# A change to a kernel

A Trainium2 kernel in Tile. Each change is traced through the code before it is run; then its result is given, and at the end why.

## The inputs

From the reference program:

~~~python
kernel_name = 'mk_decoder_postln_d1_seqx_r4_c090d8'
~~~

The reference program's inputs, by name, type and shape:

~~~text
x: float32 [4, 512, 512]
ctx_2048: float32 [4, 64, 512]
L0_attn_Wq: float32 [512, 512]
L0_attn_Wk: float32 [512, 512]
L0_attn_Wv: float32 [512, 512]
L0_attn_Wo: float32 [512, 512]
L0_xattn_ln_w: float32 [512]
L0_xattn_ln_b: float32 [512]
L0_xattn_wq: float32 [2048, 512]
L0_xattn_wq_scale: float32 []
L0_xattn_q_in_scale: float32 [512]
L0_xattn_wqx: float32 [2048, 512]
L0_xattn_wqx_scale: float32 []
L0_xattn_qx_in_scale: float32 [512]
L0_xattn_wk: float32 [1024, 512]
L0_xattn_wk_scale: float32 []
L0_xattn_k_in_scale: float32 [512]
L0_xattn_wv: float32 [1024, 512]
L0_xattn_wv_scale: float32 []
L0_xattn_v_in_scale: float32 [512]
L0_xattn_w_kv_x: float32 [2048, 512]
L0_xattn_qln_w: float32 [128]
L0_xattn_qln_b: float32 [128]
L0_xattn_kln_w: float32 [128]
L0_xattn_kln_b: float32 [128]
L0_xattn_qxln_w: float32 [128]
L0_xattn_qxln_b: float32 [128]
L0_xattn_kxln_w: float32 [128]
L0_xattn_kxln_b: float32 [128]
L0_xattn_wproj: float32 [512, 4096]
L0_xattn_proj_w_scale: float32 []
L0_xattn_proj_in_scale: float32 []
L0_xattn_proj_smooth: float32 [4096]
L0_ffn_w_gate_up: float32 [4096, 512]
L0_ffn_w_down: float32 [512, 2048]
~~~

## The kernel

This version passes the check below. Parts that the changes do not touch are left out, as marked.

~~~python
import math
from contextlib import ExitStack
import concourse.bass as bass
import concourse.tile as tile
from concourse import mybir
from concourse._compat import with_exitstack
from concourse.masks import make_identity
F32 = mybir.dt.float32
BF16 = mybir.dt.bfloat16
I32 = mybir.dt.int32
U16 = mybir.dt.uint16
F32R = mybir.dt.float32r
AF = mybir.ActivationFunctionType
ALU = mybir.AluOpType
AX = mybir.AxisListType
PSUM = bass.MemoryType.PSUM
P = 128
B, S, C = 4, 512, 512
SC = 64
NT = B * S // P
TPB = S // P
KC = C // P
G, HPG, D = 8, 2, 128
NH = G * HPG
F = 2048
FC = F // P
EPS = 1e-5
RND = 1.5 * 2.0**23
LN_W, LN_B = 0, 4
IN_SCALE = 8
SMOOTH = 24
QLN_W, QLN_B, QXLN_W, QXLN_B, KLN_W, KLN_B, KXLN_W, KXLN_B = range(56, 64)
NPAR = 64
WQ_S, WQX_S, WK_S, WV_S, PW_S, PIN_S = range(6)
# ... lines 35 to 53 left out
):
    nc = tc.nc
    sm_scale = 1.0 / math.sqrt(D)
    GP = G // 2
    nc.scalar.preload_act_table_set("natural_log_exp_and_others")
    def pool_in(stack, name, bufs, **kw):
        return stack.enter_context(tc.tile_pool(name=name, bufs=bufs, **kw))
    L, R = dict(side="left", reuse_waits="tile"), dict(side="right", reuse_waits="tile")
    const = pool_in(ctx, "const", 1)
    small = pool_in(ctx, "small", 6)
    xres = pool_in(ctx, "xres", 2 * TPB)
    keep = pool_in(ctx, "keep", 1, space=bass.MemoryType.DRAM)
    ident = const.tile([P, P], F32, name="ident")
    make_identity(nc, ident)
    nhalf = const.tile([P, 8], F32, name="nhalf")
    nc.vector.memset(nhalf, -0.5)
    x1d = [keep.tile([P, C], F32, name=f"x1d{t}", tag=f"x1d{t}") for t in range(NT)]
    x2d = [keep.tile([P, C], F32, name=f"x2d{t}", tag=f"x2d{t}") for t in range(NT)]
    def load_x(b, src, queue=nc.gpsimd, pool=xres):
        xb = [pool.tile([P, C], F32, name="x", tag="x") for _ in range(TPB)]
        for i in range(TPB):
            queue.dma_start(xb[i], src(b * TPB + i))
        return xb
    def rstd_of(var, scale=1.0):
        n = var.shape[1]
        y = small.tile([P, n], F32, name="rstd", tag=f"rstd{n}")
        nc.gpsimd.tensor_scalar(y, var, scale, EPS, ALU.mult, ALU.add)
        nc.gpsimd.tensor_tensor(y, y, nhalf[:, :n], ALU.pow)
        return y
    def transpose4(dst, src, idn):
        for c in range(4):
            nc.tensor.transpose(dst[:, c, :], src[:, c * P : (c + 1) * P], idn)
    par_t = const.tile([P, NPAR], F32, name="par_t")
    scal_t = const.tile([P, 6], F32, name="scal_t")
    inv_t = const.tile([P, SMOOTH + 2 * NH - IN_SCALE], F32, name="inv_t")
    psc_t = const.tile([P, 1], F32, name="psc_t")
    lsc_t = const.tile([P, 16], F32, name="lsc_t")
    qp_t = const.tile([P, 4], F32, name="qp_t")
    mag_t = const.tile([P, 48], F32, name="mag_t")
    tsc_t = const.tile([P, 2], F32, name="tsc_t")
    tinv_t = const.tile([P, 2], F32, name="tinv_t")
    rest_t = const.tile([P, 4 * G], F32, name="rest_t")
    flag_t = const.tile([P, 1], I32, name="flag_t")
    nrnd = const.tile([P, 1], F32, name="nrnd")
    nc.vector.memset(nrnd, -RND)
    ones = const.tile([P, P], F32, name="ones")
    nc.vector.memset(ones, 1.0)
    ident_h = const.tile([P, P], BF16, name="ident_h")
    nc.vector.tensor_copy(ident_h, ident)
    fqp = hat = lnp = quants = ps_mm = ps_t = ps_s = None
    def open_inputs(stack, right):
        nonlocal fqp, lnp, quants
        fqp = pool_in(stack, "fqp", 1)
        lnp = pool_in(stack, "lnp", 4)
        quants = pool_in(right, "quants", 4, **R)
    inputs = ctx.enter_context(ExitStack())
    right = ctx.enter_context(ExitStack())
    open_inputs(inputs, right)
    class Later:
        def __init__(self):
            self.todo, self.slot = [], 0
        def add(self, ready, due, cost, f):
            at = sum(1 for e in self.todo if e[0] <= self.slot + due)
            self.todo.insert(at, (self.slot + due, self.slot + ready, cost, f))
        def run(self, room):
            for e in list(self.todo):
                due, ready, cost, f = e
                if ready <= self.slot and (room > 0 or due <= self.slot):
                    self.todo.remove(e)
                    room -= cost
                    f()
    later = Later()
    early = []
    def run_early():
        while early:
            early.pop(0)()
    def ln_statistics(t, i, st6, mv):
        nc.vector.bn_stats(st6[:, i, :], t)
        nc.vector.bn_aggr(mv[:, i, :], st6[:, i, :])
    def ln_tiles():
        return [small.tile([P, TPB, k], F32, name=f"x_ln{k}", tag=f"x_ln{k}", bufs=3) for k in (6, 2)]
    def ln_apply(mv, src, dst, then, due=3):
        y = rstd_of(mv[:, :, 1])
        def apply(t):
            nc.vector.tensor_scalar(
                dst[t], src[t], mv[:, t, 0:1], y[:, t : t + 1], ALU.subtract, ALU.mult
            )
            then(t)
        for t in range(TPB):
            later.add(1, due, 0.6, lambda t=t: apply(t))
    def round_later(y, dst, due):
        n = y.shape[1]
        add, ms = later.add, []
        def exponent():
            ms.append(fqp.tile([P, n], BF16, name="fq_m", bufs=2))
            nc.vector.tensor_scalar(
                ms[0].bitcast(U16), y.bitcast(U16), 0x7F80, None, ALU.bitwise_and)
# ... lines 151 to 157 left out
    class Inputs:
        def __init__(self, b, xb=None, then=lambda t: None):
            xb = xb or load_x(b, lambda t: x1d[t], nc.sync)
            xbs[b] = xb
            self.qa = qas[b] = {}
            self.lns = [None] * KC
            self.xh = xh = [hat.tile([P, C], F32, name="xh", tag="hat") for _ in range(TPB)]
            ln = ln_tiles()
            for i in range(TPB):
                later.add(1, 2, 0.9, lambda i=i: ln_statistics(xb[i], i, *ln))
            later.add(1, 2, 0.0, lambda: ln_apply(ln[1], xb, xh, then))
        def turn(self, c):
            pt = ps_t.tile([P, 4, P], F32, name="pt", tag="pt")
            for i in range(TPB):
                nc.tensor.transpose(pt[:, i, :], self.xh[i][:, c * P : (c + 1) * P], ident)
            def copy():
                ln = self.lns[c] = lnp.tile([P, S], F32, name="lnT")
                nc.scalar.activation(
                    ln, pt.rearrange("p i s -> p (i s)"), AF.Identity,
                    scale=par_t[:, LN_W + c : LN_W + c + 1], bias=par_t[:, LN_B + c : LN_B + c + 1],
                )
            early.append(copy)
        def quantise(self, w, c0, due=1):
            def begin():
                if c0 == 0:
                    self.qa[w] = quants.tile([P, KC, S], F32R, name="qa", tag="qa")
                y = fqp.tile([P, 2 * S], BF16, name="fq_y", bufs=4)
                for j in range(2):
                    col = 4 * w + c0 + j
                    nc.scalar.activation(
                        y[:, j * S : (j + 1) * S], self.lns[c0 + j], AF.Copy,
                        scale=inv_t[:, col : col + 1],
                    )
                round_later(y, self.qa[w][:, c0 : c0 + 2, :].rearrange("p c s -> p (c s)"), due)
            early.append(begin)
    wl_d = {
        (gp, w, c): keep.tile([P, 2, C], F32, name="wl_d", tag=f"wl{gp}_{w}_{c}")
        for gp in range(GP) for w in range(3) for c in range(KC)
    }
    wb_d = [keep.tile([P, 8, C], BF16, name="wb_d", tag=f"wb{gp}") for gp in range(GP)]
    kx_d = {(pr, g): keep.tile([P, P], F32, name="kx_d", tag=f"kx{pr}_{g}") for pr in range(2) for g in range(G)}
    vx_d = {(pr, g): keep.tile([P, D], F32, name="vx_d", tag=f"vx{pr}_{g}") for pr in range(2) for g in range(G)}
    left = ExitStack()
    wA = pool_in(left, "wA", 1, **L)
    actA = pool_in(left, "actA", 4, **L)
    xA = pool_in(left, "xA", TPB, **L)
    hat = pool_in(left, "xh", TPB, **L)
    psA = pool_in(left, "psA", 6, space=PSUM)
    psAt = pool_in(left, "psAt", 2, space=PSUM)
    prep_stack = ExitStack()
    prep = pool_in(prep_stack, "prep", 2, **R)
    w_q, w_k, w_vT, w_o = (wA.tile([P, KC, C], F32, name=n, tag=n) for n in ("wq1", "wk1", "wvT", "wo1"))
    nc.gpsimd.dma_start(par_t, par)
    nc.gpsimd.dma_start(scal_t, scal.broadcast_to([P, 6]))
    def derive_params():
        nc.vector.reciprocal(inv_t, par_t[:, IN_SCALE : SMOOTH + 2 * NH])
        nc.vector.tensor_tensor(
            psc_t, scal_t[:, PIN_S : PIN_S + 1], scal_t[:, PW_S : PW_S + 1], ALU.mult
        )
        for w in range(4):
            nc.vector.tensor_scalar(
                lsc_t[:, 4 * w : 4 * w + 4], par_t[:, IN_SCALE + 4 * w : IN_SCALE + 4 * w + 4],
                scal_t[:, w : w + 1], None, ALU.mult,
            )
        nc.vector.tensor_scalar(qp_t, par_t[:, QLN_W : QXLN_B + 1], sm_scale, None, ALU.mult)
    def act(name):
        return actA.tile([P, 4, C], F32, name=name, tag="act")
    def product(lhs, rhs, n=C):
        ps = psA.tile([P, C], F32, name="psA_", tag="psA")
        for c in range(4):
            nc.tensor.matmul(ps[:, :n], lhsT=lhs(c), rhs=rhs(c), start=(c == 0), stop=(c == 3))
        return ps[:, :n]
    class Feature:
        def __init__(self, b):
            self.b = b
            self.xb = load_x(b, lambda t: x[t * P : (t + 1) * P, :], nc.sync, xA if b == 2 else xres)
        def gram(self):
            self.g = act("gram")
            for r in range(KC):
                yield lambda: product(
                    lambda i: self.xb[i][:, r * P : (r + 1) * P], lambda i: self.xb[i][:, r * P :],
                    C - r * P,
                ), lambda ps: nc.scalar.copy(self.g[:, r, r * P :], ps)
        def gram_by_rows(self):
            self.g = act("gram")
            def products():
                ps = [psA.tile([P, C], F32, name="psA_", tag="psA") for _ in range(KC)]
                for i in range(TPB):
                    for r in range(KC):
                        nc.tensor.matmul(
                            ps[r][:, : C - r * P], lhsT=self.xb[i][:, r * P : (r + 1) * P],
                            rhs=self.xb[i][:, r * P :], start=(i == 0), stop=(i == TPB - 1),
                        )
                return ps
            def copies(ps):
                for r in range(KC):
                    nc.scalar.copy(self.g[:, r, r * P :], ps[r][:, : C - r * P])
            yield products, copies
        def mirror(self, r, at_once=False):
            pt = ps_t.tile([P, 4, P], F32, name="ptA", tag="pt")
            for c in range(r):
                nc.tensor.transpose(pt[:, c, :], self.g[:, c, r * P : (r + 1) * P], ident)
            def copy():
                nc.vector.tensor_copy(
                    self.g[:, r, : r * P], pt[:, :r, :].rearrange("p c s -> p (c s)")
                )
            if at_once:
                copy()
            else:
                early.append(copy)
        def turn(self, i):
            if i == 0:
                self.xT = act("xT")
            turn_rows(self.xb[i], self.xT, i)
        def chain(self, name, lhs, rhs):
            dst = act(name)
            setattr(self, name, dst)
            for f in range(KC)[:: -1 if name == "h" else 1]:
                yield lambda: product(
                    lambda e: lhs[:, e, f * P : (f + 1) * P], lambda e: rhs[:, e, :]
                ), lambda ps: nc.scalar.copy(dst[:, f, :], ps)
        def scores(self):
            self.a = act("a1")
            def softmax(e, ps):
                nm = small.tile([P, 1], F32, name="nm")
                rs = small.tile([P, 1], F32, name="rsum")
                a = self.a[:, e, :]
                nc.vector.tensor_reduce(nm, ps, AX.X, ALU.max)
                nc.vector.tensor_scalar(nm, nm, -0.25, None, ALU.mult)
                nc.scalar.activation(a, ps, AF.Exp, bias=nm, scale=0.25, accum_out=rs)
                def quotients():
                    nc.vector.reciprocal(rs, rs)
                    nc.gpsimd.tensor_scalar(a, a, rs, 1.0, ALU.mult, ALU.mult)
                early.append(quotients)
# ... lines 292 to 295 left out
        def output(self):
            ln, due = ln_tiles(), 2 if self.b + 1 < B else 26
            def add(i, ps):
                nc.vector.tensor_tensor(self.xb[i], ps, self.xb[i], ALU.add)
                later.add(0, due, 0.9, lambda: ln_statistics(self.xb[i], i, *ln))
                if i == TPB - 1:
                    later.add(0, due, 0.0, lambda: ln_apply(ln[1], self.xb, self.xb, store, due + 1))
            def store(i):
                nc.sync.dma_start(x1d[self.b * TPB + i], self.xb[i])
                if i == TPB - 1 and self.b == 0:
                    later.add(0, 1, 0.0, first_inputs)
            for i in range(TPB):
# ... lines 308 to 310 left out
    def turn_rows(src, dst, i):
        pt = ps_t.tile([P, 4, P], F32, name="ptA", tag="pt")
        transpose4(pt, src, ident)
        early.append(lambda: nc.vector.tensor_copy(dst[:, :, i * P : (i + 1) * P], pt))
    def first_inputs():
        done = []
        def then(t):
            done.append(t)
            if len(done) == TPB:
                steps.extend(lambda c=c: new.turn(c) for c in range(KC))
                for w in (2, 3, 0, 1):
                    for c in (0, 2):
                        steps.extend((lambda w=w, c=c: new.quantise(w, c), lambda: None))
        new = Inputs(0, fa[0].xb, then)
    def prepare_linear(gp, w, c):
        gs = slice(2 * gp, 2 * gp + 2)
        r = prep.tile([P, 4, D], F32, name="wr", bufs=WR)
        if w < 2:
            src = wqkv[gs, :, c, QX0 * w : QX0 * w + 256].rearrange("g p n -> p g n")
            nc.sync.dma_start(r.rearrange("p (g h) d -> p g (h d)", g=2), src)
        else:
            for j in range(2):
                src = wqkv[gs, :, c, K0 + j * D : K0 + (j + 1) * D]
                nc.sync.dma_start(r[:, 2 * j : 2 * j + 2, :], src.rearrange("g p n -> p g n"))
        m = 4 if w < 2 else 2
        def center():
            mean = small.tile([P, m], F32, name="w_mean", tag=f"w_mean{m}")
            nc.vector.tensor_reduce(mean, r[:, :m, :], AX.X, ALU.add)
            nc.vector.scalar_tensor_tensor(
                r[:, :m, :], mean.unsqueeze(2).broadcast_to([P, m, D]), -1.0 / D, r[:, :m, :],
                ALU.mult, ALU.add,
            )
            early.append(first)
        def parts():
            for j, n, k in ((0, 4, w),) if w < 2 else ((0, 2, 2), (2, 2, 3)):
                yield (
                    slice(j * D, (j + n) * D), r[:, j : j + n, :].rearrange("p h d -> p (h d)"),
                    lsc_t[:, 4 * k + c : 4 * k + c + 1],
                )
        def first():
            d = prep.tile([P, 2, C], F32R, name="wd", bufs=3)
            for cols, src, scale in parts():
                nc.scalar.activation(d[:, 0, cols], src, AF.Copy, scale=scale)
            later.add(0, 3, 0.7, lambda: second(d))
        def second(d):
            for cols, src, scale in parts():
                nc.vector.scalar_tensor_tensor(
                    d[:, 1, cols], src, scale, d[:, 0, cols].bitcast(F32), ALU.mult, ALU.subtract
                )
            nc.sync.dma_start(wl_d[gp, w, c], d.bitcast(F32))
            finished()
        later.add(LAG, LAG + 4, 1.3, center)
    def prepare_proj(g, j):
        r = prep.tile([P, C], F32, name="wr", bufs=WR)
        nc.sync.dma_start(r, wproj[g, :, j, :])
        def convert():
            d = prep.tile([P, C], BF16, name="wb")
            nc.scalar.copy(d, r)
            nc.sync.dma_start(wb_d[g // 2][:, 4 * (g % 2) + j, :], d)
            nc.gpsimd.tensor_tensor(r, r, d, ALU.subtract)
            later.add(1, 2, 0.0, rest)
        def rest():
            nc.scalar.activation(r, r, AF.Abs, accum_out=rest_t[:, 4 * g + j : 4 * g + j + 1])
            finished()
        later.add(LAG, LAG + 2, 0.0, convert)
    def ternary_mean(w, n, j, i, at):
        r = prep.tile([P, C], F32, name="wr", bufs=WR)
        nc.sync.dma_start(r, w[j, :, i * C : (i + 1) * C])
        def add_up():
            nc.scalar.activation(r, r, AF.Abs, accum_out=mag_t[:, at : at + 1])
            finished()
        later.add(LAG, LAG + 2, 0.0, add_up)
    LAG, WR = 4, 10
    under_way = [0]
    def finished():
        under_way[0] -= 1
    wkv = []
    def load_context(g):
        wkv.append(prep.tile([P, KC, 2 * D], F32, name="wkv"))
        nc.gpsimd.dma_start(wkv[-1], wkvx[g])
    def context(*gs):
        def products(g):
            w = wkv.pop(0)
            pss = [psA.tile([P, C], F32, name="psA_", tag="psA") for _ in range(2)]
            for pr, ps in enumerate(pss):
                for c in range(KC):
                    nc.tensor.matmul(
                        ps[:, : 2 * D], lhsT=ctT[pr][:, c, :], rhs=w[:, c, :],
                        start=(c == 0), stop=(c == KC - 1),
                    )
            if g + 2 < G:
                load_context(g + 2)
            return pss
        def copies(g, pss):
            for pr, ps in enumerate(pss):
                st6 = small.tile([P, 6], F32, name="kx_st")
                mv = small.tile([P, 2], F32, name="kx_mv")
                nc.vector.bn_stats(st6, ps[:, :D])
                nc.vector.bn_aggr(mv, st6)
                kv = prep.tile([P, 2, D], F32, name="kv", bufs=4)
                nc.vector.tensor_copy(kv[:, 1, :], ps[:, D : 2 * D])
                nc.sync.dma_start(vx_d[pr, g], kv[:, 1, :])
                later.add(1, 1, 0.4, lambda pr=pr, ps=ps, mv=mv, kv=kv, y=rstd_of(mv[:, 1:2]): normalise(
                    pr, g, ps, mv, kv, y))
        def normalise(pr, g, ps, mv, kv, y):
            nc.vector.tensor_scalar(kv[:, 0, :], ps[:, :D], mv[:, 0:1], y, ALU.subtract, ALU.mult)
            turned.append((pr, g, kv))
# ... lines 418 to 420 left out
    def turn_context():
        pt = ps_t.tile([P, 4, P], F32, name="ptA", tag="pt")
        todo = turned[:]
        turned.clear()
        for j, (pr, g, kv) in enumerate(todo):
            nc.tensor.transpose(pt[:, j, :], kv[:, 0, :], ident)
        def copy():
            kT = prep.tile([P, 4, P], F32, name="kxT", bufs=1)
            n = len(todo)
            nc.scalar.activation(
                kT[:, :n, :], pt[:, :n, :], AF.Identity,
                scale=par_t[:, KXLN_W : KXLN_W + 1], bias=par_t[:, KXLN_B : KXLN_B + 1],
            )
            for j, (pr, g, kv) in enumerate(todo):
                nc.sync.dma_start(kx_d[pr, g], kT[:, j, :])
        early.append(copy)
# ... lines 437 to 445 left out
    def begin(jobs):
        if jobs:
            under_way[0] += 1
            jobs.pop(0)()
    def run(part, extra=(), own=0.0):
        extra = list(extra)
        for multiply, take in part:
            run_early()
            ps = multiply()
            later.run(3.0 - own - 0.6 * bool(extra))
            if later.slot > 3 and own < 1.0:
                begin(side_jobs)
                if later.slot % 2:
                    begin(sums)
            if extra:
                extra.pop(0)()
            elif steps and own < 0.85:
                steps.pop(0)()
            take(ps)
            later.slot += 1
    in_order = ctx.enter_context(ExitStack())
    in_order.enter_context(tc.manual_schedule(engines={mybir.EngineType.PE}))
# ... lines 468 to 478 left out
    for pr in range(2):
        t = prep.tile([P, KC, 2, SC], F32, name="cT", tag=f"cT{pr}", bufs=1)
# ... lines 481 to 485 left out
    nothing = [lambda: None]
    run(fa[0].gram_by_rows())
    w_vr = act("wv1")
    nc.sync.dma_start(w_vr, wv1.rearrange("(c p) f -> p c f", p=P))
    run(fa[0].chain("h", fa[0].g, w_k), [lambda: [fa[0].mirror(r, True) for r in (3, 2, 1)]])
    run(fa[0].scores(), each(lambda c: turn_rows(w_vr[:, c, :], w_vT, c), range(4)), 0.9)
    run(context(0, 1), (), 1.5)
    for b in range(B):
        me, nxt = fa[b], fa[b + 1] if b + 1 < B else None
        if nxt:
            run(nxt.gram(), 3 * nothing + [turn_context])
        else:
            run(context(6, 7), (), 1.5)
        if b + 2 < B:
            fa.append(Feature(b + 2))
        run(me.chain("m", me.a, w_o), each(nxt.mirror, (1, 2, 3)) if nxt else ())
        run(me.chain("z", w_vT, me.m), each(me.turn, range(4)) if nxt else [turn_context])
        if nxt:
            run(nxt.chain("h", nxt.g, w_k))
        run(me.output(), (), 0.8)
        if nxt:
            run(nxt.scores(), () if b + 2 < B else each(nxt.turn, range(4)), 0.9)
            if b < 2:
                run(context(2 * b + 2, 2 * b + 3), (), 1.5)
    while under_way[0] or side_jobs or sums or early or steps:
        run_early()
        later.run(3.0)
        begin(side_jobs)
        begin(sums)
        if steps:
            steps.pop(0)()
        later.slot += 1
    in_slots.close()
    tots = []
    def totals():
        for of in (mag_t[:, :32], mag_t[:, 32:], rest_t):
            tots.append(small.tile([P, 1], F32, name="t_tot"))
            nc.vector.tensor_reduce(tots[-1], of, AX.X, ALU.add)
    def totals_of_all():
        pm = ps_mm.tile([P, C], F32, name="pm", tag="mm")
        for j, tot in enumerate(tots):
            nc.tensor.matmul(pm[:, j : j + 1], lhsT=ones, rhs=tot, start=True, stop=True)
        for j, count in enumerate((2 * F * C, F * C)):
            nc.vector.tensor_scalar(tsc_t[:, j : j + 1], pm[:, j : j + 1], 1.0 / count, EPS, ALU.mult, ALU.max)
        nc.vector.reciprocal(tinv_t, tsc_t)
        nc.vector.tensor_scalar(flag_t, pm[:, 2:3], 0.0, None, ALU.not_equal)
    prep_stack.close()
    left.close()
    hatk = wts = qkp = vals = prob = probT = cross = catq = wpp = raws = None
    turned_as = {0: ("qT", 5), 1: ("qxT", 4), 2: ("kT", 4)}
    parts = 1
    def open_attention(stack, right, wl, v, p, pt, cq, wp, raw):
        nonlocal hat, hatk, wts, qkp, vals, prob, probT, cross, catq, wpp, raws, ps_mm, ps_t, ps_s
        wts = pool_in(right, "wts", wl, **R)
        qkp = pool_in(stack, "qkp", 4, **L)
        vals = pool_in(stack, "vals", v, **L)
        prob = pool_in(stack, "prob", p, **L)
        probT = pool_in(stack, "probT", pt, **L)
        cross = pool_in(stack, "cross", 2, **L)
        catq = pool_in(stack, "catq", cq, **L)
        wpp = pool_in(stack, "wpp", wp, **L)
        hat = pool_in(stack, "hat", 8 if raw else 4, **L)
        hatk = pool_in(stack, "hatk", 4, **L) if raw else hat
        if raw:
            raws = pool_in(stack, "raws", 1, **L)
        ps_mm = pool_in(stack, "ps_mm", 4, space=PSUM)
        ps_t = pool_in(stack, "ps_t", 2, space=PSUM)
        ps_s = pool_in(stack, "ps_s", 2, space=PSUM)
    st = ExitStack()
    open_attention(st, right, 8, 10, 4, 1, 6, 1, True)
    unscaled = []
    fresh = []
    def statistics():
        while fresh:
            unit, w, i, ps = fresh.pop(0)
            n = 2 if w == 2 else 4
            stt = small.tile([P, n, 3], F32, name="qk_st", tag=f"qk_st{n}")
            for j in range(n // 2):
                nc.vector.bn_stats(
                    stt[:, 2 * j : 2 * j + 2, :].rearrange("p a b -> p (a b)"),
                    ps[:, 2 * j * D : (2 * j + 2) * D].rearrange("p (h d) -> p d h", h=2),
                )
            unscaled.append((unit, w, n, ps, rstd_of(stt[:, :, 2], 1.0 / D)))
    def scale(but=0):
        while len(unscaled) > but:
            unit, w, n, ps, y = unscaled.pop(0)
            xn = (hat if n == 4 else hatk).tile([P, n, D], F32, name="xn", tag="hat")
            nc.vector.tensor_tensor(
                xn, ps[:, : n * D].rearrange("p (h d) -> p h d", h=n),
                y.unsqueeze(2).broadcast_to([P, n, D]), ALU.mult,
            )
            unit.xn[w].append(xn)
    def flush():
        statistics()
        scale()
        while early or later.todo:
            run_early()
            later.run(0)
            later.slot += 1
    def head_inv(col):
        at = SMOOTH - IN_SCALE + col
        return inv_t[:, at : at + 1]
    class Unit:
        def __init__(self, u):
            self.b, self.gp = divmod(u, GP)
            self.xn = {0: [], 1: [], 2: []}
            self.qT, self.qxT, self.kT = [], [], []
            self.cq = {}
            self.half = {}
            self.kx, self.vx = {}, {}
        def load_linear(self, w):
            ws = [wts.tile([P, 2, C], F32R, name="wl", tag="wl") for _ in range(KC)]
            for c in range(KC):
                nc.sync.dma_start(ws[c].bitcast(F32), wl_d[self.gp, w, c])
            return ws
        def linear(self, w, i):
# ... lines 602 to 607 left out
            ps = ps_mm.tile([P, C], F32, name="pl", tag="mm")
            for a, at, n in ((2, 0, 256), (3, 256, 256)) if w == 2 else ((w, 0, C),):
                for c in range(KC):
                    for k in range(2):
                        nc.tensor.matmul(
                            ps[:, at : at + n], lhsT=self.qa[a][:, c, ts],
                            rhs=self.ws[c][:, k, at : at + n],
                            start=(c == 0 and k == 0), stop=(c == KC - 1 and k == 1),
                        )
            fresh.append((self, w, i, ps))
            if w == 2:
                self.val.append(vals.tile([P, 2 * D], F32, name="val"))
                nc.scalar.copy(self.val[i], ps[:, 2 * D :])
        def turn(self, w, j):
            dst, (name, n) = (self.qT, self.qxT, self.kT)[w], turned_as[w]
            if w == 2:
                sc, bi = par_t[:, KLN_W : KLN_W + 1], par_t[:, KLN_B : KLN_B + 1]
            else:
                sc, bi = qp_t[:, 2 * w : 2 * w + 1], qp_t[:, 2 * w + 1 : 2 * w + 2]
            pt = ps_t.tile([P, 4, P], F32, name="pt", tag="pt")
            for i in range(TPB):
                nc.tensor.transpose(pt[:, i, :], self.xn[w][i][:, j, :], ident)
            def copy():
                t = qkp.tile([P, S], F32, name=name, tag=name, bufs=n)
                nc.scalar.activation(
                    t, pt.rearrange("p i s -> p (i s)"), AF.Identity, scale=sc, bias=bi
                )
                dst.append(t)
            early.append(copy)
        def score(self, h, i):
            self.ps = ps_s.tile([P, S], F32, name="ps", tag="pt")
            nc.tensor.matmul(
                self.ps, lhsT=self.qT[h][:, i * P : (i + 1) * P], rhs=self.kT[h // 2],
                start=True, stop=True,
            )
            self.nm = small.tile([P, 1], F32, name="nm")
            nc.vector.tensor_reduce(self.nm, self.ps, AX.X, ALU.max, negate=True)
        def exponents(self):
            self.p = prob.tile([P, S], F32, name="p", tag="p")
            self.rs = small.tile([P, 1], F32, name="rsum")
            nc.scalar.activation(self.p, self.ps, AF.Exp, bias=self.nm, accum_out=self.rs)
        def quotients(self):
            nc.vector.reciprocal(self.rs, self.rs)
            nc.gpsimd.tensor_scalar(self.p, self.p, self.rs, 1.0, ALU.mult, ALU.mult)
        def turn_score(self, i, p):
            if i == 0:
                self.pT = probT.tile([P, TPB, S], F32, name="pT")
            pt = ps_t.tile([P, 4, P], F32, name="pt", tag="pt")
            transpose4(pt, p, ident)
            nc.scalar.copy(self.pT[:, :, i * P : (i + 1) * P], pt)
        def value(self, h):
            po = ps_mm.tile([P, S], F32, name="po", tag="mm")
            j = h // 2
            for c in range(TPB):
                nc.tensor.matmul(
                    po, lhsT=self.val[c][:, j * D : (j + 1) * D], rhs=self.pT[:, c, :],
                    start=(c == 0), stop=(c == TPB - 1),
                )
            early.append(lambda: self.finish(0, j, h % 2, po))
        def finish(self, half, j, h, po):
            if h == 0:
                self.half[half] = fqp.tile([P, 2 * S], BF16, name="fq_y", bufs=4)
            y = self.half[half]
            inv = head_inv(half * NH + (2 * self.gp + j) * HPG + h)
            nc.scalar.activation(y[:, h * S : (h + 1) * S], po, AF.Copy, scale=inv)
            if h == 1:
                q = catq.tile([P, 2, S], BF16 if parts == 1 else F32R, name="cq")
                round_later(y, q.rearrange("p h s -> p (h s)"), 1)
                self.cq[j, half] = q
        def load_context(self, j):
            g = 2 * self.gp + j
            pr, bh = self.b // 2, (self.b % 2) * SC
            self.kx[j] = cross.tile([P, SC], F32, name="kxT")
            nc.sync.dma_start(self.kx[j], kx_d[pr, g][:, bh : bh + SC])
            self.vx[j] = cross.tile([P, D], F32, name="vx")
            for h in range(HPG):
                nc.sync.dma_start(self.vx[j][h * SC : (h + 1) * SC, :], vx_d[pr, g][bh : bh + SC, :])
        def context_scores(self, j):
            ps = ps_s.tile([P, TPB, HPG, SC], F32, name="psx", tag="pt")
            for i in range(TPB):
                for h in range(HPG):
                    nc.tensor.matmul(
                        ps[:, i, h, :], lhsT=self.qxT[2 * j + h][:, i * P : (i + 1) * P],
                        rhs=self.kx[j], start=True, stop=True,
                    )
            mx = small.tile([P, TPB * HPG], F32, name="mx")
            rs = small.tile([P, TPB * HPG], F32, name="rsx")
            ps3 = ps.rearrange("p i h t -> p (i h) t")
            wide = lambda t: t.unsqueeze(2).broadcast_to([P, TPB * HPG, SC])
            def exponents():
                p3 = self.p3 = prob.tile([P, TPB * HPG, SC], F32, name="p3", tag="p3", bufs=1)
                nc.vector.tensor_tensor(p3, ps3, wide(mx), ALU.subtract)
                nc.scalar.activation(p3, p3, AF.Exp)
            def quotients():
                nc.vector.reciprocal(rs, rs)
                nc.gpsimd.tensor_tensor(self.p3, self.p3, wide(rs), ALU.mult)
            later.add(1, 1, 0.7, lambda: nc.vector.tensor_reduce(mx, ps3, AX.X, ALU.max))
            later.add(1, 1, 0.7, exponents)
            later.add(2, 2, 0.7, lambda: nc.vector.tensor_reduce(rs, self.p3, AX.X, ALU.add))
            later.add(2, 2, 0.2, quotients)
        def context_turn(self):
            pt = ps_t.tile([P, 4, P], F32, name="pt", tag="pt")
            transpose4(pt, self.p3.rearrange("p a t -> p (a t)"), ident)
            def copy():
                self.pxT = cross.tile([P, S], F32, name="pxT", bufs=1)
                nc.scalar.copy(self.pxT, pt.rearrange("p i s -> p (i s)"))
            early.append(copy)
        def context_values(self, j):
            for h in range(HPG):
                po = ps_mm.tile([P, S], F32, name="po", tag="mm")
                hs = slice(h * SC, (h + 1) * SC)
                nc.tensor.matmul(po, lhsT=self.vx[j][hs, :], rhs=self.pxT[hs, :], start=True, stop=True)
                early.append(lambda h=h, po=po: self.finish(1, j, h, po))
        def load_out(self, pairs=()):
            if parts == 1:
                wb = wpp.tile([P, 8, C], BF16, name="wb", tag="wp")
                nc.sync.dma_start(wb, wb_d[self.gp])
                self.wp = [(wb[:, k, :],) for k in range(8)]
                return
            self.wp = [None] * 8
            for k in (4 * j + 2 * half + h for j, half in pairs for h in range(HPG)):
                r = wpp.tile([P, C], F32, name="wr", tag="wr", bufs=1)
                nc.sync.dma_start(r, wproj[2 * self.gp + k // 4, :, k % 4, :])
                w = wpp.tile([P, 2, C], F32R, name="wp", tag="wp")
                nc.scalar.copy(w[:, 0, :], r)
                nc.vector.tensor_tensor(w[:, 1, :], r, w[:, 0, :].bitcast(F32), ALU.subtract)
                self.wp[k] = w[:, 0, :], w[:, 1, :]
        def out(self, i, pairs, first=True, last=True):
            if first:
                self.pp[i] = ps_mm.tile([P, C], F32, name="pp", tag="mm")
            pp = self.pp[i]
            terms = [
                (self.cq[j, half][:, h, i * P : (i + 1) * P], w)
                for j, half in pairs for h in range(HPG) for w in self.wp[4 * j + 2 * half + h]
            ]
            for n, (q, w) in enumerate(terms):
                nc.tensor.matmul(
                    pp, lhsT=q, rhs=w, start=(first and n == 0), stop=(last and n == len(terms) - 1)
                )
            if not last:
                return
            done = self.gp == GP - 1 and pairs[-1] == (1, 0)
            xb = xbs[self.b]
            if i == 0 and done:
                self.ln = ln_tiles()
            def add():
                nc.vector.scalar_tensor_tensor(xb[i], pp, psc_t, xb[i], ALU.mult, ALU.add)
                if done:
                    later.add(0, 2, 0.9, lambda: ln_statistics(xb[i], i, *self.ln))
                if done and i == TPB - 1:
                    later.add(0, 2, 0.0, lambda: ln_apply(self.ln[1], xb, xb, store))
            def store(t):
                nc.sync.dma_start(x2d[self.b * TPB + t], xb[t])
            later.add(1, 1, 0.8, add)
    PAIRS = (0, 0), (0, 1), (1, 1), (1, 0)
    gu, dn = [], []
    ternary = [(wgu, j, 0) for j in range(8)] + [(wdn, j, 1) for j in range(4)]
    tern_d = [keep.tile([P, 4 * C], BF16, name="tern_d", tag=f"tern{k}") for k in range(12)]
    def prepare_ternary(k, part):
        src, j, mean = ternary[k]
        cols = slice(part * C, (part + 1) * C)
        r = raws.tile([P, C], F32, name="raw")
        nc.sync.dma_start(r, src[j][:, cols])
        def last():
            nc.vector.tensor_scalar(r, r, -1.0, RND, ALU.max, ALU.add)
            early.append(finish)
        def finish():
            t = raws.tile([P, C], BF16, name="tern")
            nc.scalar.activation(t, r, AF.Identity, bias=nrnd)
            nc.sync.dma_start(tern_d[k][:, cols], t)
        later.add(1, 2, 0.3, lambda: nc.vector.tensor_scalar(
            r, r, tinv_t[:, mean : mean + 1], 1.0, ALU.mult, ALU.min))
        later.add(2, 3, 0.3, last)
    NU = B * GP
    xbs[0] = load_x(0, lambda t: x1d[t], nc.sync)
    units = {0: Unit(0)}
    inputs_of = {}
    in_slots = ExitStack()
    in_slots.enter_context(tc.manual_schedule(engines={
        mybir.EngineType.DVE, mybir.EngineType.Activation, mybir.EngineType.Pool}))
    def warm(*pieces):
        run_early()
        for f, *a in pieces:
            f(*a)
        statistics()
        scale(1)
        later.run(0)
        later.slot += 1
    me = units[0]
    for i in range(TPB):
        warm((me.linear, 2, i))
    for i in range(TPB):
        warm((me.linear, 1, i), *[[(totals,)], [(totals_of_all,)], [], []][i])
    for i, (w, j) in enumerate(((2, 0), (2, 1), (1, 0), (1, 1))):
        warm((me.linear, 0, i), (me.turn, w, j))
    units[1] = Unit(1)
    warm((me.turn, 1, 2), (units[1].linear, 2, 0))
    warm((me.turn, 1, 3))
    warm((me.turn, 0, 0))
    def plan(u):
        me, last, nxt = units[u], units.get(u - 1), units.get(u + 1)
        pl = {s: [] for s in range(16)}
        def add(s, f, *a):
            pl[s].append(lambda: f(*a))
        if nxt:
            for s, w, i in LINEARS[u == 0 :]:
                add(s, nxt.linear, w, i)
        if u == 0:
            for j in range(1, 4):
                add(j, me.turn, 0, j)
        else:
            add(0, me.turn, 0, 3)
            for j in range(4):
                add(1 + j, me.turn, 1, j)
        if nxt:
            for s, w, j in TURNS:
                add(s, nxt.turn, w, j)
        for j, (l, a, t, v) in enumerate(CONTEXT):
            add(l, me.load_context, j)
            add(a, me.context_scores, j)
            add(t, me.context_turn)
            add(v, me.context_values, j)
        if last:
            add(1, last.load_out)
            last.pp = {}
            for i, s in enumerate(OUT):
                add(s, last.out, i, PAIRS)
        if not (me.gp == GP - 2 and me.b + 1 < B) and len(prepared) < 12:
            for part in range(4):
                add(4 * part, prepare_ternary, len(prepared), part)
            prepared.append(u)
        b = me.b + 1
        if me.gp == GP - 2 and b < B:
            add(0, lambda: inputs_of.update({b: Inputs(b)}))
            for c in range(KC):
                add(5 + c, lambda c=c: inputs_of[b].turn(c))
            quants_at = ((6, 2, 0, 3), (8, 2, 2, 3), (10, 3, 0, 3), (12, 3, 2, 2), (14, 0, 0, 5))
        elif me.gp == GP - 1 and b < B:
            quants_at = ((2, 0, 2, 3), (4, 1, 0, 3), (7, 1, 2, 3))
        else:
            quants_at = ()
        for s, *how in quants_at:
            add(s, lambda how=how: inputs_of[b].quantise(*how))
        return pl
    prepared = []
    LINEARS = (
        (0, 2, 0), (1, 2, 1), (3, 2, 2), (5, 2, 3), (7, 0, 0), (8, 0, 1), (9, 0, 2), (11, 0, 3),
        (12, 1, 0), (13, 1, 1), (13, 1, 2), (15, 1, 3),
    )
    TURNS = (9, 2, 0), (10, 2, 1), (13, 0, 0), (14, 0, 1), (15, 0, 2)
    CONTEXT = (1, 4, 8, 9), (6, 8, 12, 13)
    OUT = 5, 7, 9, 11
    scored = []
    heads = []
    for u in range(NU):
        if 0 < u < NU - 1:
            units[u + 1] = Unit(u + 1)
        me = units[u]
        pl = plan(u)
        for s in range(16):
            h, i = divmod(s, TPB)
            run_early()
            me.score(h, i)
            scale()
            if i == 2 and heads:
                me.exponents()
                m, k = heads.pop(0)
                m.value(k)
            if len(scored) == 2:
                m, *k = scored.pop(0)
                m.turn_score(*k)
            if i != 2 or u + h == 0:
                me.exponents()
            scored.append((me, i, me.p))
            if i == TPB - 1:
                heads.append((me, h))
            for f in pl[s]:
                f()
            later.run(0.9)
            me.quotients()
            statistics()
            later.run(0.9)
            later.slot += 1
            if u == NU - 1 and s == 0:
                right.close()
                right = ctx.enter_context(ExitStack())
                wf = pool_in(ctx, "wf", 1, **R)
                for k in range(12):
                    t = wf.tile([P, 4 * C], BF16, name=f"tern_{k}", tag=f"tern_{k}")
                    nc.sync.dma_start(t, tern_d[k])
                    (gu if k < 8 else dn).append(t)
    me = units[NU - 1]
    me.pp = {}
    me.load_out()
    run_early()
    for m, *k in scored:
        m.turn_score(*k)
    later.run(9)
    me.value(3)
    for i in range(3):
        me.out(i, PAIRS[:3], True, False)
    later.slot += 1
    for _ in range(3):
        run_early()
        later.run(9)
        later.slot += 1
    for i in range(TPB):
        if i == 3:
            me.out(i, PAIRS)
        else:
            me.out(i, PAIRS[3:], False, True)
    flush()
    in_slots.close()
    right.close()
    st.close()
    inputs.close()
    def feed_forward():
        with ExitStack() as st:
            pool = lambda name, bufs, **kw: st.enter_context(tc.tile_pool(name=name, bufs=bufs, **kw))
            act = pool("act", 3, reuse_waits="tile")
            ps_h = pool("ps_h", 4, space=PSUM)
            ps_f = pool("ps_f", 3, space=PSUM)
            ps_d = pool("ps_d", 1, space=PSUM)
            def largest(src, name):
                sc = small.tile([P, 1], F32, name=name)
                nc.vector.tensor_reduce(sc, src, AX.X, ALU.max, apply_absolute_value=True)
                return sc
            def factors(sc, name, w_scale):
                inv = small.tile([P, 1], F32, name=f"{name}_inv")
                ds = small.tile([P, 1], F32, name=f"{name}_ds")
                nc.vector.tensor_scalar(sc, sc, EPS, 1.0 / 127.0, ALU.max, ALU.mult)
                nc.vector.reciprocal(inv, sc)
                nc.vector.tensor_tensor(ds, sc, w_scale, ALU.mult)
                return inv, ds
            def integers(dst, tmp, src, inv):
                nc.gpsimd.tensor_scalar(tmp, src, inv, RND, ALU.mult, ALU.add)
                nc.gpsimd.tensor_scalar(dst, tmp, 1.0, -RND, ALU.mult, ALU.add)
            class Token:
                def __init__(self, t):
                    self.t = t
                    self.x = xres.tile([P, C], F32, name="x", tag="x")
                    nc.sync.dma_start(self.x, x2d[t])
                def scale_in(self):
                    self.inv, self.ds = factors(largest(self.x, "xi_sc"), "xi", tsc_t[:, 0:1])
                def round_in(self):
                    self.xi = act.tile([P, C], BF16, name="xi_i")
                    integers(self.xi, act.tile([P, C], F32, name="xi_r"), self.x, self.inv)
                def turn_in(self):
                    pt = ps_f.tile([P, 4, P], BF16, name="ptf")
                    transpose4(pt, self.xi, ident_h)
                    self.xiT = act.tile([P, KC, P], BF16, name="xiT")
                    nc.scalar.copy(self.xiT, pt)
                def up(self, j):
                    if j == 0:
                        self.h = act.tile([P, F], F32, name="h")
                    pg = ps_h.tile([P, C], F32, name="pg", tag="ph")
                    pu = ps_h.tile([P, C], F32, name="pu", tag="ph")
                    for ps, w in ((pg, gu[2 * j]), (pu, gu[2 * j + 1])):
                        for c in range(KC):
                            nc.tensor.matmul(
                                ps, lhsT=self.xiT[:, c, :], rhs=w[:, c * C : (c + 1) * C],
                                start=(c == 0), stop=(c == KC - 1),
                            )
                    hj = self.h[:, j * C : (j + 1) * C]
                    nc.scalar.activation(hj, pg, AF.Silu, scale=self.ds)
                    nc.vector.scalar_tensor_tensor(hj, pu, self.ds, hj, ALU.mult, ALU.mult)
                def largest_mid(self, k):
                    sc = largest(self.h[:, 2 * k * C : 2 * (k + 1) * C], f"hi_sc{k}")
                    if k == 0:
                        self.sc = sc
                    else:
                        nc.vector.tensor_tensor(sc, sc, self.sc, ALU.max)
                        self.inv2, self.ds2 = factors(sc, "hi", tsc_t[:, 1:2])
                def round_mid(self, k):
                    if k == 0:
                        self.hi, self.hiT = act.tile([P, F], BF16, name="hi_i"), []
                    cs = slice(2 * k * C, 2 * (k + 1) * C)
                    integers(self.hi[:, cs], self.h[:, cs], self.h[:, cs], self.inv2)
                def turn_mid(self, j):
                    pt = ps_f.tile([P, 4, P], BF16, name="ptf")
                    transpose4(pt, self.hi[:, j * C : (j + 1) * C], ident_h)
                    ht = act.tile([P, 4, P], BF16, name="hiT", bufs=8)
                    nc.scalar.copy(ht, pt)
                    self.hiT.append(ht)
                def down(self):
                    self.pd = ps_d.tile([P, C], F32, name="pd", tag="pd")
                    for f in range(FC):
                        nc.tensor.matmul(
                            self.pd, lhsT=self.hiT[f // 4][:, f % 4, :],
                            rhs=dn[f // 4][:, (f % 4) * C : (f % 4 + 1) * C],
                            start=(f == 0), stop=(f == FC - 1),
                        )
                def add(self):
                    nc.vector.scalar_tensor_tensor(self.x, self.pd, self.ds2, self.x, ALU.mult, ALU.add)
                    st6 = small.tile([P, 6], F32, name="y_st")
                    self.mv = small.tile([P, 2], F32, name="y_mv")
                    nc.vector.bn_stats(st6, self.x)
                    nc.vector.bn_aggr(self.mv, st6)
                    self.y = rstd_of(self.mv[:, 1:2])
                def finish(self):
                    nc.vector.tensor_scalar(
                        self.x, self.x, self.mv[:, 0:1], self.y, ALU.subtract, ALU.mult
                    )
                    nc.sync.dma_start(out[self.t * P : (self.t + 1) * P, :], self.x)
            toks = {t: Token(t) for t in range(4)}
            for t in range(2):
                toks[t].scale_in()
                toks[t].round_in()
            toks[0].turn_in()
            for t in range(NT + 3):
                me, soon, later = toks.get(t), toks.get(t + 1), toks.get(t + 2)
                last, back, done = toks.get(t - 1), toks.get(t - 2), toks.get(t - 3)
                if t + 4 < NT:
                    toks[t + 4] = Token(t + 4)
                if done:
                    done.add()
                if last and t <= NT:
                    last.round_mid(1)
                for j in range(4):
                    if me:
                        me.up(j)
                    if j == 1 and soon:
                        soon.turn_in()
                    if j == 0 and later:
                        later.scale_in()
                        later.round_in()
                    if j == 1 and me:
                        me.largest_mid(0)
                    if j == 2 and done:
                        done.finish()
                    if back:
                        back.turn_mid(j)
                if back:
                    back.down()
                if me:
                    me.largest_mid(1)
                    me.round_mid(0)
    others = {mybir.EngineType.DVE, mybir.EngineType.Activation, mybir.EngineType.Pool}
    with tc.manual_schedule(engines=others):
        feed_forward()
    in_order.close()
    rest = nc.values_load(flag_t[0:1, 0:1], min_val=0, max_val=1)
    with tc.If(rest > 0):
        st = ExitStack()
        parts = 2
        turned_as = {0: ("qT", 4), 1: ("qxT", 4), 2: ("kT", 2)}
        open_inputs(st, st)
        open_attention(st, st, 4, 4, 2, 1, 2, 2, False)
        for b in range(B):
            new = Inputs(b)
            flush()
            for c in range(KC):
                new.turn(c)
                flush()
            for w in range(4):
                for c in (0, 2):
                    new.quantise(w, c)
                    flush()
            for gp in range(GP):
                me = Unit(b * GP + gp)
                me.pp = {}
                for w in (2, 0, 1):
                    for i in range(TPB):
                        me.linear(w, i)
                        flush()
                    for j in range(2 if w == 2 else 4):
                        me.turn(w, j)
                        flush()
                for j in range(2):
                    for h in (2 * j, 2 * j + 1):
                        for i in range(TPB):
                            me.score(h, i)
                            me.exponents()
                            me.quotients()
                            me.turn_score(i, me.p)
                        me.value(h)
                        flush()
                    me.load_context(j)
                    me.context_scores(j)
                    flush()
                    me.context_turn()
                    flush()
                    me.context_values(j)
                    flush()
                    for half in (1, 0):
                        me.load_out(((j, half),))
                        for i in range(TPB):
                            me.out(i, ((j, half),))
                            flush()
        st.close()
        feed_forward()
def _layout(i):
    import numpy as np
    def a(name):
        return np.asarray(i[name])
    def xa(name):
        return a("L0_xattn_" + name)
    def cols(v):
        return v.reshape(-1, P).T
    def heads(w, n):
        return w.reshape(G, n, KC, P).transpose(0, 3, 2, 1)
# ... lines 1109 to 1145 left out
def kernel(**inputs):
# ... lines 1147 to 1150 left out
    args = [
        nc.dram_tensor(name, v.shape, mybir.dt.from_np(v.dtype), kind="ExternalInput").ap()
        for name, v in arrays.items()
    ]
    args.append(nc.dram_tensor("out_0_dram", (B * S, C), F32, kind="ExternalOutput").ap())
# ... lines 1156 to 1160 left out
~~~

## The check

Each version is built for the chip and then run in the instruction-level simulator with its race detector on. The run must end, and the outputs must be finite and agree with the reference within bounds. A version can fail by a data race, a semaphore race, a deadlock, NaN or inf, wrong values, a read of memory that it has not written, or a refusal by the build. The simulator fills memory that was never written with NaN and refuses most reads of bytes that still belong to an earlier tile. Tile gives a tile its slot at its first write; tiles of one tag take their slots in the order in which the code first writes them, while other ready work may be reordered; a deadlock over slots is found when the kernel is built.

## Change 1, to the kernel above

~~~diff
--- before.py
+++ after.py
@@ -830,8 +830,10 @@
         if last:
             add(1, last.load_out)
             last.pp = {}
-            for i, s in enumerate(OUT):
+            for i, s in enumerate(OUT if nxt else OUT[:2]):
                 add(s, last.out, i, PAIRS)
+            if not nxt:
+                add(3, me.load_out)
         if not (me.gp == GP - 2 and me.b + 1 < B) and len(prepared) < 12:
             for part in range(4):
                 add(4 * part, prepare_ternary, len(prepared), part)
@@ -896,14 +898,18 @@
                     t = wf.tile([P, 4 * C], BF16, name=f"tern_{k}", tag=f"tern_{k}")
                     nc.sync.dma_start(t, tern_d[k])
                     (gu if k < 8 else dn).append(t)
-    me = units[NU - 1]
+                wpp = pool_in(right, "wpp_end", 1, **R)
+    me, last = units[NU - 1], units[NU - 2]
     me.pp = {}
-    me.load_out()
     run_early()
-    for m, *k in scored:
+    for n, (m, *k) in enumerate(scored):
         m.turn_score(*k)
+        last.out(2 + n, PAIRS)
     later.run(9)
     me.value(3)
+    later.slot += 1
+    run_early()
+    later.run(0)
     for i in range(3):
         me.out(i, PAIRS[:3], True, False)
     later.slot += 1
~~~

### Trace

1. The hunks in order.
 - Hunk 1, `plan`: with `nxt` None (only u = NU-1 = 15), `last.out` stays at slots 5 and 7. `last.out(2)` and `last.out(3)` leave slots 9 and 11. `add(3, me.load_out)` is new. Touched: tag "wp", tag "cq", tag "mm" of `ps_mm`.
 - Hunk 2a: after slot 0 of unit 15, `wpp` names a new pool "wpp_end", bufs 1, on the right.
 - Hunk 2b: after the loop, `me.load_out()` is gone and `last` is units[14]. Each remaining `turn_score` is followed by `last.out(2 + n, PAIRS)`.
 - Hunk 2c: `slot += 1`, `run_early()` and `later.run(0)` come before the first `me.out`.

2. Does "wpp_end" fit? `right.close()` gives back `wts`, 8 x 4096 = 32768 bytes, and `quants`, 4 x 8192 = 32768, so 65536. `wf` takes 12 x 4096 = 49152 and the new pool 8 x 512 x 2 = 8192, so 57344. It fits in the range given back. The pool sits above `wf`, and `right.close()` at the end removes it. Closed.

3. Which pool does each load use? The rebinding happens at the end of slot 0, while `last.load_out` runs at slot 1 and `me.load_out` at slot 3. Both call `wpp.tile(... tag="wp")` and `parts == 1`, so both take the single slot of "wpp_end". The old `wpp` pool is left unused from then on. Unit 15's DMA therefore waits until unit 14's `wb` is released, after `last.out(3)`. Does that wait form a cycle? The DMA is on the sync queue, which neither manual schedule names, so other ready loads (`load_context` at slots 1 and 6) can go ahead of it. Its only readers are `me.out`, placed on PE after `last.out(3)`. There is no cycle here, only lost prefetch.

4. How many entries are left in `scored`? Each slot pops one when the length is 2 and appends one, so two remain: (15, i=2) and (15, i=3) of head 3. Thus n = 0, 1 gives i = 2, 3. All four rows of unit 14 are produced. `last.gp` is 2, so `done` is False and no statistics are queued from it. Closed.

5. PSUM "mm", four slots. The tail allocates pp(last,2), pp(last,3), po of `value(3)`, then pp(me,0), pp(me,1), pp(me,2). Counted from unit 15's slot 0, the two last adds are `later.add(1, 1, ...)` at slot 16, and the new `slot += 1` makes them due at 17, where `later.run(0)` runs them. `run_early()` first copies po out through `finish`. The releases precede the later allocations in each engine's order, so hunk 2c closes this question.

6. Do unit 14's `cq` tiles now live too long? The pool is `catq = pool_in(stack, "catq", cq, **L)` with cq = 6 (arguments `8, 10, 4, 1, 6, 1`). Every `out(i, PAIRS)` reads all four pairs of its unit, so unit 14's four tiles are free only when `last.out(3)` has run. That was slot 11 before and is after the loop now.

7. Count the first writes by hand in unit 15.
 - Head 3 of unit 14 is valued at slot 2 (`i == 2 and heads`), and `finish` runs at slot 3, making unit 14's fourth tile. Live: 4.
 - `context_values(0)` is at slot 9 (CONTEXT[0] = 1, 4, 8, 9). `finish` at slot 10 makes cq[0,1]. Live: 5.
 - Head 1 is valued at slot 10, and `finish` at slot 11 makes cq[0,0]. Live: 6.
 - `context_values(1)` is at slot 13 (CONTEXT[1] = 6, 8, 12, 13). `finish` at slot 14 makes cq[1,1]. Live would be 7, with 6 slots.
 In the passing code the four old tiles ended at slot 11, so the third new one found space. The same holds for a middle unit, where OUT stays 5, 7, 9, 11. Only the last unit exceeds the pool.

8. When is cq[1,1] first written? The tail of `round_later` is left out, so its exact steps and engine are not shown. The printed use bounds the time: a `finish` at slot 3 must be complete before `last.out(0)` at slot 5, whose matmuls are traced before slot 5's `later.run`. So the rounding begun at slot 3 ends by slot 4. `due` is 1, and `Later.run` takes every entry with `due <= self.slot`, whatever the room. For the slot 14 call, the write then likely belongs to slot 14 or slot 15, and with that due it would normally come in slot 15's first `later.run(0.9)` at the latest.

9. What follows it on its engine? DVE, Activation and Pool are under `in_slots.enter_context(tc.manual_schedule(...))`, so they keep code order. Slot 15 runs `later.run(0.9)` and then `me.quotients()`: `nc.vector.reciprocal(self.rs, self.rs)` on DVE, then `nc.gpsimd.tensor_scalar(self.p, ...)` on Pool. If the rounding write is on DVE, the reciprocal stands behind it; if on Pool, the scaling of p does. Were it on Activation, only the copies after it would be held and the transposes could use the two `ps_t` slots, so that case would not close a cycle. The printed `exponent` step is on DVE. The final rounding arithmetic on a pair of tensors suits DVE or Pool, though the line itself is not visible.

10. What does PE do? It is under its own manual schedule. After the loop its order is turn_score(15, i=2), `last.out(2)`, turn_score(15, i=3), `last.out(3)`. The second transpose reads p of slot 15, which needs the reciprocal and the Pool scaling of step 9. The chain is: cq[1,1] write waits for a "cq" slot; the slot waits for `last.out(3)`; that stands on PE behind the transpose of slot 15's p; that transpose waits for `quotients`; and `quotients` stands behind the cq[1,1] write. PE cannot pass its own matmul, and the manual engines cannot pass theirs. That is a closed cycle over slots.

11. Could the second `later.run` of slot 15 carry the write instead? It would then follow `quotients`, and the cycle would open. That requires a rounding step whose due exceeds the `due` passed, which is possible only in the hidden lines.

12. Numbers otherwise: both units add into `xb[i]` by DVE in code order, and unit 14's adds are traced before unit 15's, so statistics come after both. No wrong value or unwritten read appears.

13. Weighing: the space and PSUM changes close, and the shared "wp" slot only delays a load. The "cq" pool is over-subscribed by one from slot 14 of the last unit, and its missing release lies on PE behind work that needs the blocked engine. The forecast is a slot deadlock, found when the kernel is built. The remaining doubt is the hidden engine and placement of the last step of `round_later`.

Verdict before the run: it deadlocks (chance of passing: 10 in 100).

### Result

The version deadlocked.

~~~text
DeadlockException: Deadlock detected!
Tile x_15505 (needed by I-15506, InstDMACopy from kernel.py::955) is waiting for a slot of tag 'x' (without tag= or offset=, a tile's tag is its name) of pool 'xres' (bufs=8); all of that tag's slots are held by x_10907, x_10908, x_10909, x_10910, x_15468, x_15470, x_15472, x_15474.
Tile wb_14999 (needed by I-15000, InstDMACopy from kernel.py::724) is waiting for a slot of tag 'wp' of pool 'wpp_end' (bufs=1); all of that tag's slots are held by wb_14945.
Tile cq_15286 (needed by I-15313, InstTensorTensor from kernel.py::156) is waiting for a slot of tag 'cq' (without tag= or offset=, a tile's tag is its name) of pool 'catq' (bufs=6); all of that tag's slots are held by cq_14580, cq_14618, cq_14784, cq_14978, cq_15188, cq_15219.
If the tiles on a line above must be live at the same time, raise bufs= for their tag or give some of them another tag.
  line 1162, in kernel: with tile.TileContext(nc) as tc:
~~~

## Trying a fix

Step 7 found it. Tag 'cq' of 'catq' (bufs=6) lists four tiles of unit 14 (cq_14580 to cq_14978) and two of unit 15 (cq_15188, cq_15219); cq_15286 is the seventh. The 'wp' line waits on the same `last.out(3)`; the 'x' line is downstream.

~~~diff
--- before.py
+++ after.py
@@ -900,4 +900,5 @@
                     (gu if k < 8 else dn).append(t)
                 wpp = pool_in(right, "wpp_end", 1, **R)
+                catq = pool_in(right, "catq_end", 4, **R)
     me, last = units[NU - 1], units[NU - 2]
     me.pp = {}
~~~

From slot 3 of unit 15 the "cq" tiles enter "catq_end": one of unit 14, then three of unit 15, filling four slots. The fifth follows `value(3)`, behind `last.out(3)` on PE, so its wait closes no cycle. The pool takes 4 x 2048 = 8192 bytes, and 57344 + 8192 = 65536 fills the returned range exactly. That tight fit, and a tail fault hidden by the deadlock, are the remaining risks. Chance of passing: 84 in 100.

The patched version passed the check.

The run confirms that a second "cq" pool cures the deadlock at the build; the patched version was then run in the simulator only, not on a chip. "wpp_end" still has one slot, so unit 15's `wb`, asked for at slot 3, still waits for `last.out(3)`; that wait now ends, and the blocked "x" wait ends too. By the recount, the last 8192 bytes of the returned range are spent. No version with the other hunks but without hunk 2c was run, so its need is unproven.

## Why change 1 failed

The rule is the message's: a tile waits while all slots of its tag are held. The wait becomes a deadlock when the release cannot come before the blocked write has run, for example through an engine's code order under a manual schedule or through data. Before the change, `last.out(3)` at slot 11 was the last reader of unit 14's "cq" tiles, so slot 14 found room.

On a chip. The build stops while the instructions are being ordered, so no program exists and nothing reaches a chip.

The trace in hindsight. The forecast was right. Step 7 decided it: "Live would be 7, with 6 slots" recounts correctly. Step 10 supplied the chain.

Step 9 is false where it says of Activation that "only the copies after it would be held". Step 8 allows the write in slot 14, and `me.exponents()` of slot 15 would then also stand behind it, so the cycle would close there too. The reported `InstTensorTensor` likely makes that branch moot.

Steps 8, 9 and 11 rested on left-out lines of `round_later`. The result settles step 11's doubt that the cycle might open, though not the write's engine or exact place. Step 3's reading of the "wp" wait as harmless agrees with the patched version.

To carry over. When a change delays the last readers of a rotating tag, recount the live tiles at each later first write against `bufs`. If one exceeds it, check whether the delayed reader needs, for example through its data or through any engine's code order, something that comes only after the waiting write.
